# Cross-attention with residual, normalisation and a top-two expert feed-forward layer

A Trainium2 kernel in raw Bass, and a series of changes to it. Each change is traced through the code, then its result is given.

The kernel runs eight attention passes, four groups of heads for each half of the 1024 queries, over 50 full key tiles and a tail of 4 keys. On the safe path the tensor engine writes scores into two three-bank PSUM buffers, the scalar engine turns most tiles into `probs` with `Exp`, and the vector engine evaluates the key tiles listed in `D_PLAN` with a range-reduced polynomial. An Else branch computes the same attention head by head, with a row maximum, when the value in `flag` is zero. The output projection, residual, normalisation, a main feed-forward layer and two gated experts follow, and part of the first half's work is done while the second half's attention still runs. Each engine has its own instruction stream, and counted semaphores order every hand-over between engines and the dependent steps within the vector engine.

## The inputs

The reference program's inputs, by name, type and shape:

~~~text
x: float32 [1, 1024, 128]
ctx_768: float32 [1, 6404, 96]
L0_xattn_Wq: float32 [128, 128]
L0_xattn_bq: float32 [128]
L0_xattn_Wk: float32 [96, 128]
L0_xattn_bk: float32 [128]
L0_xattn_Wv: float32 [96, 128]
L0_xattn_bv: float32 [128]
L0_xattn_Wo: float32 [128, 128]
L0_xattn_bo: float32 [128]
L0_ffn_alpha: float32 []
L0_ffn_w_gate: float32 [128, 8]
L0_ffn_b_gate: float32 [8]
L0_ffn_W1m: float32 [128, 512]
L0_ffn_b1m: float32 [512]
L0_ffn_W2m: float32 [512, 128]
L0_ffn_b2m: float32 [128]
L0_ffn_W1e: float32 [8, 128, 512]
L0_ffn_b1e: float32 [8, 512]
L0_ffn_W2e: float32 [8, 512, 128]
L0_ffn_b2e: float32 [8, 128]
~~~

## The kernel

This version passes the check below. Parts that the changes do not touch are left out, as marked.

~~~python
from contextlib import ExitStack
import concourse.bass as bass
from concourse import mybir
import math
F32, F32R, BF16, I32, U32 = mybir.dt.float32, mybir.dt.float32r, mybir.dt.bfloat16, mybir.dt.int32, mybir.dt.uint32
ALU, ACT, AX = mybir.AluOpType, mybir.ActivationFunctionType, mybir.AxisListType
P = 128
NQ, C, CK, NK = 1024, 128, 96, 6404
H, D = 16, 8
E, HID, TOPK = 8, 512, 2
SCALE = float(D) ** -0.5
CLAMP, EPS = 10000.0, 1e-5
SAFE_RANGE = 60.0
SAFE_SCORE = 0.999 * CLAMP
QT = NQ // P
FULL = NK // P
TAIL = NK - FULL * P
BANK = 512
KCH = -(-NK // BANK)
NHALF = NQ // BANK
GH = 4
NG = H // GH
QUAD = P // GH
PARTS = 2
SLOTS = PARTS * PARTS
assert SLOTS * D == QUAD and GH * QUAD == P
NSEG = 10
SEG_T = FULL // NSEG
SEG_C = SEG_T * P
NSB = 2
CPT = 3
QSCALE = SCALE / (4.0 * math.log(2.0))
ESCALE = 4.0 * math.log(2.0)
V9 = D + 1
VCH = -(-(FULL + 1) // 4)
FFN_LOADS = 10
CTX_AT = [0, 4, 12, 24, 37, FULL]
V_ORDER = [0, KCH // 2] + [c for c in range(1, VCH) if c != KCH // 2]
NPR = 4
BO_BANK = 3 + (KCH - 3) % 3
FLAG_AHEAD = 3
BOUND_AT = 4
CB = HID // P
MIX_BANK = 5
NORM_GAP = 2
EPI_AT = [2, 4, 8, 10, 11, 12, 13]
D_GAP = 6
EPI_BANK = 1
OUT_TILES = [(0, QT // 2), (QT // 2, 3 * QT // 4), (3 * QT // 4, QT)]
ALPHA_COL = C + (E + 1) * CB
assert FULL % NSEG == 0
MAGIC = 1.5 * 2.0 ** 21 + 0.25 * 383
C5 = 1.3595107320097566
R0 = 0.7929909
A1, B1 = 0.17040694762516811, 1.272584845263978
A2, B2 = -1.1993498695574036, 0.7288907538224542
PASSES = [(g, half) for half in range(NHALF) for g in range(NG)]
NP = len(PASSES)
LAST_OF_HALF = [max(p for p, (_, h) in enumerate(PASSES) if h == half) for half in range(NHALF)]
D_PLAN = [
    (0, 49, (22, 26, 30, 33), 46),
    (0, 48, (37, 41, 44, 48), 61),
    (1, 34, (52, 56, 60, 69), 81),
    (1, 49, (73, 76, 80, 84), 97),
    (1, 48, (88, 92, 95, 99), 111),
    (2, 24, (103, 106, 110, 114), 129),
    (2, 34, (118, 122, 132, 136), 148),
    (2, 49, (140, 143, 147, 151), 163),
    (2, 48, (154, 158, 162, 166), 178),
    (3, 29, (170, 173, 177, 181), 191),
    (3, 39, (184, 194, 198, 202), 214),
    (3, 49, (205, 209, 213, 216), 229),
    (3, 48, (220, 224, 228, 232), 244),
    (4, 29, (235, 239, 243, 246), 252),
    (4, 49, (270, 274, 278, 281), 294),
    (4, 48, (285, 289, 292, 296), 309),
    (5, 34, (300, 304, 308, 318), 331),
    (5, 49, (322, 326, 329, 333), 345),
    (5, 48, (337, 340, 344, 348), 361),
    (6, 24, (352, 356, 359, 363), 378),
    (6, 34, (367, 370, 381, 385), 397),
    (6, 49, (388, 392, 396, 400), 412),
    (6, 48, (404, 407, 411, 415), 427),
    (7, 24, (418, 422, 426, 430), 440),
    (7, 39, (434, 443, 447, 450), 463),
    (7, 49, (454, 458, 462, 466), 478),
    (7, 48, (469, 473, 477, 480), 486),
]
DKT = [[kt for p, kt, _, _ in D_PLAN if p == q] for q in range(NP)]
STEPS = [(p, kt) for p in range(NP) for kt in range(FULL + 1) if kt not in DKT[p]]
CHUNKS = [(n, j) for n, (_, kt) in enumerate(STEPS) for j in (range(GH) if kt < FULL else [None])]
NT = len(CHUNKS) // CPT
assert len(CHUNKS) % CPT == 0
STEP_TILE = [max(c for c, (m, _) in enumerate(CHUNKS) if m == n) // CPT for n in range(len(STEPS))]
PASS_END = [max(STEP_TILE[n] for n, (p, _) in enumerate(STEPS) if p == q) for q in range(NP)]
VALUES = sorted([(t, 0, n) for n, t in enumerate(STEP_TILE)] + [(v, 1, d) for d, (_, _, _, v) in enumerate(D_PLAN)])
VALUES_PASS = [STEPS[i][0] if kind == 0 else D_PLAN[i][0] for _, kind, i in VALUES]
VALUES_OF_PASS = [[i for i, q in enumerate(VALUES_PASS) if q == p] for p in range(NP)]
assert VALUES_PASS == sorted(VALUES_PASS)
VALUES_OF_D = {i: n for n, (_, kind, i) in enumerate(VALUES) if kind == 1}
SPARE = sorted([(t, "score", GH * d + j) for d, (_, _, at, _) in enumerate(D_PLAN) for j, t in enumerate(at)]
               + [(PASS_END[p] + NORM_GAP, "tokens", p) for p in range(NP - 1)])
SPARE_OF = {(kind, i): n for n, (_, kind, i) in enumerate(SPARE)}
D_ROWS = [GH * d + j for d in range(len(D_PLAN)) for j in range(GH)]
def values_through(t):
    last = max(CHUNKS[CPT * t + m][0] for m in range(CPT))
    return max(n for n, (_, kind, i) in enumerate(VALUES) if kind == 0 and i == last) + 1
def tile_of_segment(p, s):
    return max(c for c, (n, _) in enumerate(CHUNKS)
               if STEPS[n][0] == p and (STEPS[n][1] < FULL and STEPS[n][1] // SEG_T == s)) // CPT
def spare_of_segment(p, s):
    return max([SPARE_OF["score", GH * d + GH - 1] + 1 for d, (q, kt, _, _) in enumerate(D_PLAN)
                if q == p and kt // SEG_T == s], default=0)
def pass_at(t):
    return min(p for p in range(NP) if t <= PASS_END[p])
def pv_bank(p):
    return p % 2
def seg_cols(s):
    return s * SEG_C, (s + 1) * SEG_C if s < NSEG - 1 else NK
def build(nc, x, ctx, wq, bq, wk, bk, wv, bv, wo, bo, alpha, w_gate, b_gate, w1m, b1m, w2m, b2m,
          w1e, b1e, w2e, b2e, out):
    k_dram = nc.dram_tensor("k_dram", (H, PARTS, D, NK), F32, kind="Internal").ap()
    q_dram = nc.dram_tensor("q_dram", (H, D, PARTS, NQ), F32, kind="Internal").ap()
    with ExitStack() as stack:
        def sb(name, shape, dt=F32):
            return stack.enter_context(nc.sbuf_tensor(name, shape, dt))
        def sem(name):
            return stack.enter_context(nc.semaphore(name))
# ... lines 129 to 209 left out
        ps = [stack.enter_context(nc.psum_tensor(f"ps{i}", [P, CPT * BANK], F32)) for i in range(NSB)]
        po = [stack.enter_context(nc.psum_tensor(f"po{i}", [P, BANK], F32)) for i in range(NHALF)]
        def bank(i, rows=P, cols=BANK):
            return ps[i // CPT][0:rows, i % CPT * BANK:i % CPT * BANK + cols]
        x_in, wk_in, wts_in, wv_in, tail_in, ffn_in = (sem(n) for n in ("x_in", "wk_in", "wts_in", "wv_in", "tail_in", "ffn_in"))
# ... lines 215 to 236 left out
        rows_psum, attention_done = sem("rows_psum"), sem("attention_done")
        attT_psum, attT_ready = sem("attT_psum"), sem("attT_ready")
        gq_ready, gs_psum, gs_copied, gs_shifted, gexp_ready, gpT_psum, gpT_ready, go_done, gfin_psum, gfin_ready = (
            sem(n) for n in ("gq_ready", "gs_psum", "gs_copied", "gs_shifted", "gexp_ready", "gpT_psum", "gpT_ready", "go_done", "gfin_psum", "gfin_ready"))
        y_psum, y_taken, logit_psum, exp_gate, topk_ready, mix_ready, mixb_psum, mixb_taken = (
            sem(n) for n in ("y_psum", "y_taken", "logit_psum", "exp_gate", "topk_ready", "mix_ready", "mixb_psum", "mixb_taken"))
        w2_scaled, hid_psum, hid_ready, ffn2_done, bsum_ready, b1s_ready, rows_taken = (
            sem(n) for n in ("w2_scaled", "hid_psum", "hid_ready", "ffn2_done", "bsum_ready", "b1s_ready", "rows_taken"))
        w1_in, w2_in, b2_in = [sem(f"w1_in{e}") for e in range(TOPK)], [sem(f"w2_in{e}") for e in range(TOPK)], sem("b2_in")
        msum_ready, ffn_psum, res_ready, out_stored = sem("msum_ready"), sem("ffn_psum"), sem("res_ready"), sem("out_stored")
        block = stack.enter_context(nc.Block())
        def store_k(sp, s):
            a, b = seg_cols(s)
            sp.wait_ge(kparts_ready, s + 1)
            for part in range(PARTS):
                sp.dma_start(k_dram[:, part, :, a:b],
                             kparts[:, s % 2, part, 0:b - a].bitcast(F32)).then_inc(kparts_stored[s % 2], 16)
# ... lines 254 to 260 left out
        def load_k_tail(sp):
            sp.wait_ge(kparts_stored[(NSEG - 1) % 2], 16 * PARTS * ((NSEG - 1) // 2 + 1))
            for g in range(NG):
                rows = k_dram[GH * g:GH * (g + 1), :, :, FULL * P:NK].rearrange("j a d n -> (j a d) n")
                sp.dma_start(ktc[:, g, :], rows.unsqueeze(1).broadcast_to([P // PARTS, PARTS, TAIL])).then_inc(ktail_in, 16)
        def load_q(sp, g):
            for j in range(GH):
                rows = q_dram[GH * g + j, :, :, :].rearrange("d r n -> (d r) n")
                sp.dma_start(qst[QUAD * j:QUAD * (j + 1), g, :].bitcast(F32),
                             rows.unsqueeze(0).broadcast_to([PARTS, PARTS * D, NQ])).then_inc(qst_in[g], 16)
        def evac_ctxT(act, c):
            a, b = c * BANK, min((c + 1) * BANK, NK)
            act.wait_ge(ctxT_psum, c + 1)
            act.activation(ctxT[0:CK, a:b], bank(c % 3, CK, b - a), ACT.Copy).then_inc(ctxT_ready, 1)
        def evac_k(act, c):
            a, b = c * BANK, min((c + 1) * BANK, NK)
# ... lines 277 to 279 left out
        def evac_v(act, nth):
            c = V_ORDER[nth]
            n = min(4, FULL + 1 - 4 * c)
            act.wait_ge(v_psum, nth + 1)
            act.activation(v9[:, 4 * c:4 * c + n, :, 0:D], po[nth % 2][:, 0:n * P].rearrange("p (t h d) -> p t h d", h=H, d=D),
                           ACT.Copy).then_inc(v_done, 1)
        def load_expert(engine, e):
            i = engine.value_load(topi[0:1, e:e + 1], min_val=0, max_val=E - 1)
            engine.dma_start(w1s[:, e, :], w1e[bass.ds(i, 1), :, :].rearrange("e d n -> (e d) n")).then_inc(w1_in[e], 16)
            engine.dma_start(w2s[:, e, :, :], w2e[bass.ds(i, 1), :, :].rearrange("e (c p) d -> p (e c) d", p=P)).then_inc(w2_in[e], 16)
            engine.dma_start(b2rows[0:1, 1 + e, :], b2e[bass.ds(i, 1), :]).then_inc(b2_in, 16)
        @block.sync
        def _(sp):
            rows = ctx[0, 0:FULL * P, :].rearrange("(p t) c -> p t c", t=FULL)
            for i, (t0, t1) in enumerate(zip(CTX_AT[:-1], CTX_AT[1:])):
                sp.dma_start(ctx_sb[:, t0:t1, :], rows[:, t0:t1, :]).then_inc(ctx_in[i], 16)
                if i == 0:
                    sp.dma_start(xres[:, :, :], x[0].rearrange("(t p) c -> p t c", p=P)).then_inc(x_in, 16)
            sp.dma_start(ctx_tail[:, :], ctx[0, FULL * P:NK, :]).then_inc(tail_in, 16)
            for b in range(PARTS):
                sp.wait_ge(qparts_ready, b + 1)
                sp.dma_start(q_dram[:, :, b, :], qparts[:, b, :].bitcast(F32)).then_inc(qparts_stored, 16)
            sp.wait_ge(qparts_stored, 16 * PARTS)
            load_q(sp, 0)
            store_k(sp, 0)
            load_k(sp, 0, 0)
            sp.wait_ge(flag_ready, 1)
            safe = sp.value_load(flag[0:1, 0:1], min_val=0, max_val=1)
            with sp.If(safe != 0):
                for s in range(1, NSEG):
                    store_k(sp, s)
                    if s >= 2:
                        load_k(sp, 0, s - 1)
                load_k(sp, 0, NSEG - 1)
                load_k_tail(sp)
                for g in range(1, NG):
                    load_q(sp, g)
                for p in range(1, NP):
                    for s in range(NSEG):
                        sp.wait_ge(scores_ready, tile_of_segment(p - 1, s) + 1)
                        if spare_of_segment(p - 1, s):
                            sp.wait_ge(spare_psum, spare_of_segment(p - 1, s))
                        load_k(sp, p, s)
            with sp.Else():
                sp.wait_ge(kst_in[0], 16)
                sp.wait_ge(qst_in[0], 16 * GH)
            sp.wait_ge(topk_ready, 1)
            load_expert(sp, 0)
            for n, (t0, t1) in enumerate(OUT_TILES):
                sp.wait_ge(res_ready, n + 1)
                sp.dma_start(out[0, t0 * P:t1 * P, :].rearrange("(t p) c -> p t c", p=P), xn[:, t0:t1, :]).then_inc(out_stored, 16)
            sp.wait_ge(out_stored, 16 * len(OUT_TILES))
        @block.gpsimd
        def _(pool):
            pool.memset(ident[:, :], 0.0).then_inc(const_zero, 1)
            pool.memset(ones[:, :], 1.0).then_inc(const_ready, 1)
            pool.memset(hmask[:, :], 1.0).then_inc(const_zero, 1)
            pool.wait_ge(const_zero, 1)
            pool.affine_select(out=ident[:, :], in_=ident[:, :], compare_op=ALU.not_equal, fill=1.0, base=0,
                               pattern=[[-1, P]], channel_multiplier=1).then_inc(const_ready, 1)
            pool.wait_ge(const_zero, 2)
            pool.affine_select(out=hmask[:, :], in_=hmask[:, :], compare_op=ALU.is_ge, fill=0.0, base=0,
                               pattern=[[-D, H]], channel_multiplier=1).then_inc(const_zero, 1)
            pool.wait_ge(const_zero, 3)
            pool.affine_select(out=hmask[:, :], in_=hmask[:, :], compare_op=ALU.is_ge, fill=0.0, base=D - 1,
                               pattern=[[D, H]], channel_multiplier=-1).then_inc(const_ready, 1)
            pool.wait_ge(const_ready, 3)
            pool.memset(region_ctxT[CK:CK + 1, :], 1.0).then_inc(pads_ready, 1)
            pool.wait_ge(pads_ready, 1)
            pool.memset(tailT[:, :], 0.0).then_inc(pads_ready, 1)
            pool.wait_ge(pads_ready, 2)
            pool.memset(ktail[:, :, :].bitcast(F32), 0.0).then_inc(pads_ready, 1)
            for dst, src in ((wv_sb[0:CK, :], wv), (wv_sb[CK:CK + 1, :], bv)):
                pool.dma_start(dst, src).then_inc(wv_in, 16)
            for dst, src in ((bsum[0:1, 0, :], bo), (wo_sb[:, :], wo), (mix[0:1, 3:4], alpha), (wg[:, :], w_gate), (bg[:, :], b_gate),
                             (w1m_sb[:, :], w1m), (w2m_sb[:, :, :], w2m.rearrange("(c p) d -> p c d", p=P)),
                             (b1rows[0:E * CB, :], b1e.rearrange("e (c p) -> (e c) p", p=P)),
                             (b1rows[E * CB:(E + 1) * CB, :], b1m.rearrange("a (c p) -> (a c) p", p=P)),
                             (b2rows[0:1, 0, :], b2m)):
                pool.dma_start(dst, src).then_inc(ffn_in, 16)
            pool.memset(v9[:, :, :, D:V9], 1.0).then_inc(vones_ready, 1)
            pool.memset(vtail[:, :, :], 0.0).then_inc(vones_ready, 1)
            for j in range(GH):
                pool.wait_ge(vones_ready, 2 + j)
                pool.memset(vtail[QUAD * j:QUAD * j + TAIL, :, QUAD * j + D:QUAD * j + V9], 1.0).then_inc(vones_ready, 1)
            pool.wait_ge(vones_ready, 2 + GH)
            pool.memset(powers[:, :], -0.5).then_inc(powers_ready, 1)
            pool.wait_ge(powers_ready, 1)
            pool.memset(euler[:, :], math.e).then_inc(powers_ready, 1)
            pool.wait_ge(powers_ready, 2)
            for n in range(NHALF):
                pool.wait_ge(var_ready, 2 + n)
                r = slice(n * QT // 2, (n + 1) * QT // 2)
                pool.tensor_tensor(rstd[:, 3, r], rstd[:, 0, r], powers[:, 0:QT // 2], ALU.pow).then_inc(std_ready, 1)
            pool.wait_ge(msum_ready, 2)
            pool.tensor_tensor(gate[0:1, 2, :], euler[:, :], gate[0:1, 1, :], ALU.pow).then_inc(exp_gate, 1)
        @block.scalar
        def _(act):
# ... lines 378 to 406 left out
            with act.If(safe != 0):
                for t in range(NT):
                    act.wait_ge(scores_ready, t + 1)
                    if t >= NPR:
                        act.wait_ge(pv_done, values_through(t - NPR))
                    act.activation(probs[:, t % NPR, :], ps[t % NSB][:, :], ACT.Exp, scale=ESCALE).then_inc(exp_ready, 1)
                if D_PLAN:
                    act.wait_ge(d_ready, len(D_PLAN) * GH // 2)
            with act.Else():
                with act.Fori(0, H) as h:
# ... lines 417 to 421 left out
            act.activation(hid[0][:, :, 0:BANK], pre[:, :, :], ACT.Gelu_apprx_tanh).then_inc(main0_ready, 1)
            def hidden(n):
                e, r = (0, CB + n) if n < CB else divmod(n + CB, CB * NHALF)
                half, cb = divmod(r, CB)
                act.wait_ge(hid_psum, n + 1)
                if e == 1 and r == 0:
                    act.wait_ge(b1s_ready, 1)
                if e == 2 and r == 0:
                    act.wait_ge(ffn2_done, 1)
                bias = b1T[:, E * CB + cb:E * CB + cb + 1] if e == 0 else b1s[:, e - 1, cb:cb + 1]
                act.activation(hid[e % 2][:, cb, half * BANK:(half + 1) * BANK], bank(n % 4),
                               ACT.Gelu_apprx_tanh, bias=bias).then_inc(hid_ready, 1)
            act.wait_ge(xnT_psum, 2 * NHALF)
            act.activation(xnT[:, BANK:NQ], bank(4), ACT.Copy, accum_out=msum[:, 1:2]).then_inc(xnT_ready, 1)
            for n in range(CB):
                hidden(n)
            act.wait_ge(topk_ready, 1)
            load_expert(act, 1)
            for n in range(CB, CB + TOPK * CB * NHALF):
                hidden(n)
        @block.vector
        def _(dve):
            v = nc.vector
            def chain(step):
                count = [0]
                def link(ins):
                    count[0] += 1
                    ins.then_inc(step, 1)
                    dve.wait_ge(step, count[0])
                return link
            link = chain(dve_step)
            def statistics(tiles, link):
# ... lines 454 to 460 left out
                if tiles.stop - tiles.start == QT:
                    v.tensor_scalar(rstd[:, 0, r], mv[:, r, 1], EPS, 0.25, ALU.add, ALU.mult).then_inc(var_ready, 1)
                else:
                    v.tensor_scalar(rstd[:, 0, r], mv[:, r, 1], EPS, None, ALU.add).then_inc(var_ready, 1)
            def scale_rows(tiles):
                for t in tiles:
                    v.tensor_scalar(xn[:, t, :], xres[:, t, :], mv[:, t, 0:1], rstd[:, 3, t:t + 1],
                                    ALU.subtract, ALU.mult).then_inc(xn_ready, 1)
            def refine(tiles, link):
                r = slice(tiles.start, tiles.stop)
# ... lines 471 to 479 left out
            dve.wait_ge(wts_in, 48)
            v.tensor_scalar(bqs[:, :], bqc[:, :], QSCALE, None, ALU.mult).then_inc(bqs_ready, 1)
            for n in range(NHALF):
                dve.wait_ge(xnT_psum, n + 1)
                v.tensor_copy(xnT[:, n * BANK:(n + 1) * BANK], po[n][:, :]).then_inc(xnT_ready, 1)
            def range_k(c):
                a, b = c * BANK, min((c + 1) * BANK, NK)
                dve.wait_ge(k_ready, c + 1)
                return v.tensor_reduce(kmax[:, c:c + 1], kT[:, a:b], AX.X, ALU.max, apply_absolute_value=True)
# ... lines 489 to 518 left out
            v.tensor_scalar(bounds[:, 0:H], hmask[:, :], kcol[:, 0:1], SCALE / SAFE_RANGE, ALU.mult, ALU.mult)
            v.tensor_scalar(bounds[:, H:2 * H], hmask[:, :], kcol[:, 2:3], SCALE / SAFE_SCORE, ALU.mult, ALU.mult).then_inc(bounds_ready, 1)
            link(v.tensor_reduce(kcol[:, 3:4], ksum[:, :], AX.X, ALU.add))
            link(v.tensor_tensor(kcol[:, 5:6], kcol[:, 3:4], bkc[:, :], ALU.add))
            v.tensor_scalar(kcol[:, 4:5], kcol[:, 5:6], 0.0, None, ALU.mult).then_inc(bounds_ready, 1)
            dve.wait_ge(rows_psum, 1)
            v.tensor_copy(bob[:, :], bank(BO_BANK)[:, 0:C])
            v.tensor_scalar(mixb[:, 0:1], bank(BO_BANK)[:, ALPHA_COL:ALPHA_COL + 1], 0.1, 1.0, ALU.max, ALU.min)
            v.tensor_copy(b1T[:, :], bank(BO_BANK)[:, C:C + (E + 1) * CB]).then_inc(rows_taken, 1)
            link(v.tensor_scalar(mix[:, 0:1], mix[:, 3:4], 0.1, 1.0, ALU.max, ALU.min))
            link(v.tensor_scalar(gate[0:1, 7, 0:1], mix[:, 0:1], -1.0, 1.0, ALU.mult, ALU.add))
# ... lines 530 to 534 left out
            link(v.tensor_tensor(grow[:, 1:2], grow[:, 0:1], ps[0][0:1, BANK:BANK + 1], ALU.add))
            v.tensor_scalar(flag[:, :], grow[:, 1:2], 1.0, None, ALU.is_lt).then_inc(flag_ready, 1)
            halves = [range(n * QT // 2, (n + 1) * QT // 2) for n in range(NHALF)]
            def residual(n, y, link):
                r = slice(halves[n].start, halves[n].stop)
                dve.wait_ge(y_psum, n + 1)
                v.tensor_tensor(xres[:, r, :], y.rearrange("p (t c) -> p t c", c=C), xres[:, r, :], ALU.add).then_inc(y_taken, 1)
                dve.wait_ge(y_taken, n + 1)
                statistics(halves[n], link)
            def take_first_attT():
                dve.wait_ge(attT_psum, 1)
                v.tensor_copy(attT[:, 0:BANK], po[EPI_BANK][:, :]).then_inc(attT_ready, 1)
            def second_half_residual(link):
                dve.wait_ge(attT_psum, NHALF)
                v.tensor_copy(attT[:, BANK:NQ], bank(4)).then_inc(attT_ready, 1)
                residual(1, bank(5), link)
            def first_half_main(link):
                take_first_attT()
                residual(0, po[EPI_BANK][:, :], link)
                dve.wait_ge(std_ready, 2)
                scale_rows(halves[0])
                dve.wait_ge(xnT_psum, NHALF + 1)
                v.tensor_copy(xnT[:, 0:BANK], po[EPI_BANK][:, :]).then_inc(xnT_ready, 1)
                dve.wait_ge(xnT_ready, NHALF + 1)
                link(v.tensor_reduce(msum[:, 0:1], xnT[:, 0:BANK], AX.X, ALU.add))
                for cb in range(CB):
                    dve.wait_ge(pre_psum, cb + 1)
                    v.tensor_scalar(pre[:, cb, :], po[EPI_BANK][:, :], b1T[:, E * CB + cb:E * CB + cb + 1], None,
                                    ALU.add).then_inc(pre_taken, 1)
            def add_bo(link):
                dve.wait_ge(rows_taken, 1)
                v.tensor_scalar(w2m_sb[:, :, :], w2m_sb[:, :, :], mixb[:, 0:1], None, ALU.mult).then_inc(w2_scaled, 1)
                for t in range(QT):
                    last = v.tensor_tensor(xres[:, t, :], xres[:, t, :], bob[:, :], ALU.add)
                link(last)
            dve.wait_ge(flag_ready, 1)
            safe = dve.value_load(flag[0:1, 0:1], min_val=0, max_val=1)
            with dve.If(safe != 0):
# ... lines 573 to 578 left out
                for j in range(GH):
                    r = slice(QUAD * j, QUAD * (j + 1))
                    v.tensor_copy(vtail[r, :, QUAD * j:QUAD * j + D],
                                  v9[r, FULL, :, 0:D].rearrange("p (g j) d -> p g j d", g=NG)[:, :, j, :]).then_inc(vtail_ready, 1)
                dve.wait_ge(ktail_in, 16 * NG)
                dve.wait_ge(pads_ready, 3)
# ... lines 585 to 587 left out
                def normalise(p, tok):
                    g, half = PASSES[p]
                    tok4 = tok.rearrange("p (t j m) -> p t j m", j=GH, m=QUAD)
                    tiles = slice(halves[half].start, halves[half].stop)
                    n = tiles.stop - tiles.start
                    flink(v.reciprocal(rden[:, tiles, :], tok4[:, :, :, D]))
                    return v.tensor_tensor(att_tok[:, tiles, g * GH * D:(g + 1) * GH * D].rearrange("p t (j d) -> p t j d", j=GH),
                                           tok4[:, :, :, 0:D],
                                           rden[:, tiles, :].unsqueeze(3).broadcast_to([P, n, GH, D]), ALU.mult)
                def take_sums(p):
                    dve.wait_ge(pv_done, VALUES_OF_PASS[p][-1] + 1)
                    v.tensor_copy(oraw[:, p % 2, :], po[pv_bank(p)][:, :]).then_inc(o_taken, 1)
                d_done = [0]
                d_stage = [0] * (len(D_PLAN) * GH // 2)
                d_mark = {}
                def d_count(key, ins):
                    d_done[0] += 1
                    d_mark[key] = d_done[0]
                    ins.then_inc(d_step, 1)
                def split_exponent(c, n):
                    i, m = divmod(c, 2)
                    part = slice(m * BANK, (m + 1) * BANK)
                    src = po[1 - pv_bank(pass_at(SPARE[n][0]))][:, :]
                    dve.wait_ge(spare_psum, n + 1)
                    d_count(("u", c), v.tensor_scalar(du[:, i % 2, part], src, MAGIC, None, ALU.add))
                    pair_until(i - 1, 1 + 3 * m)
                    dve.wait_ge(d_step, d_mark["u", c])
                    v.scalar_tensor_tensor(df[:, i % 2, part], du[:, i % 2, part], MAGIC, src,
                                           ALU.subtract, ALU.subtract).then_inc(spare_taken, 1)
                    pair_until(i - 1, 3 + 3 * m)
                def pair_until(i, stage):
                    if i < 0:
                        return
                    u, f, q = du[:, i % 2, :], df[:, i % 2, :], dq[:, :]
                    d, half = divmod(i, 2)
                    res = dres[:, d % 2, half * 2 * BANK:(half + 1) * 2 * BANK]
                    while d_stage[i] < stage:
                        d_stage[i] += 1
                        if d_stage[i] == 1:
                            dve.wait_ge(d_step, d_mark["u", 2 * i + 1])
                            dve.wait_ge(spare_taken, SPARE_OF["score", 2 * i + 1] + 1)
                            d_count(("e", i), v.tensor_scalar(u.bitcast(U32), u.bitcast(U32), 23, None, ALU.logical_shift_left))
                        elif d_stage[i] == 2:
                            if d >= 2:
                                dve.wait_ge(pv_done, VALUES_OF_D[d - 2] + 1)
                            if half == 0:
                                p, kt, _, _ = D_PLAN[d]
                                heads = slice(GH * PASSES[p][0], GH * (PASSES[p][0] + 1))
                                v.tensor_scalar(vd[:, d % 2, :].rearrange("p (h m) -> p h m", m=V9), v9[:, kt, heads, :],
                                                C5, None, ALU.mult)
                            d_count(("q1", i), v.scalar_tensor_tensor(res, f, A1, f, ALU.add, ALU.mult))
                        elif d_stage[i] == 3:
                            d_count(("q2", i), v.scalar_tensor_tensor(q, f, A2, f, ALU.add, ALU.mult))
                        elif d_stage[i] == 4:
                            dve.wait_ge(d_step, max(d_mark["q1", i], d_mark["e", i]))
                            d_count(("p1", i), v.scalar_tensor_tensor(res, res, B1, u, ALU.add, ALU.mult))
                        elif d_stage[i] == 5:
                            dve.wait_ge(d_step, max(d_mark["p1", i], d_mark["q2", i]))
                            d_count(("p2", i), v.scalar_tensor_tensor(res, q, B2, res, ALU.add, ALU.mult))
                        else:
                            dve.wait_ge(d_step, d_mark["p2", i])
                            v.scalar_tensor_tensor(res, f, R0, res, ALU.subtract, ALU.mult).then_inc(d_ready, 1)
                for n, (_, kind, i) in enumerate(SPARE):
                    if kind == "score":
                        split_exponent(i, n)
                        if n + 1 == len(SPARE) or SPARE[n + 1][1] != "score" or SPARE[n + 1][0] > SPARE[n][0] + D_GAP:
                            pair_until((i + 1) // 2 - 1, 6)
                    else:
                        take_sums(i)
                        dve.wait_ge(spare_psum, n + 1)
                        ins = normalise(i, po[1 - pv_bank(i + 1)][:, :])
                        ins.then_inc(spare_taken, 1)
                        if i == LAST_OF_HALF[0]:
                            first_half_main(flink)
                take_sums(NP - 1)
                dve.wait_ge(tok_psum, 1)
                normalise(NP - 1, bank(0)).then_inc(attention_done, NHALF)
                second_half_residual(flink)
            with dve.Else():
                glink = chain(gen_step)
                glink(v.memset(gen[:, :], 0.0))
                dve.wait_ge(vones_ready, 2 + GH)
                dve.wait_ge(kst_in[0], 16)
                dve.wait_ge(v_done, VCH)
                add_bo(glink)
                glink(v.tensor_scalar(kT[:, :], kT[:, :], bkc[:, 0:1], None, ALU.add))
                with dve.Fori(0, H) as h:
                    with dve.Fori(0, QT) as t:
                        nth = h * QT + t
                        v.tensor_scalar(qm[:, :], qT[:, bass.ds(t * P, P)], hmask[:, bass.ds(h, 1)], None, ALU.mult).then_inc(gq_ready, 1)
                        for c in range(KCH):
                            a, b = c * BANK, min((c + 1) * BANK, NK)
# ... lines 680 to 682 left out
                        def lstep(ins, n):
                            ins.then_inc(gen_loop_step, 1)
                            dve.wait_ge(gen_loop_step, nth * 8 + n)
# ... lines 686 to 690 left out
                        lstep(v.tensor_reduce(gen[:, 4:5], srow[:, :], AX.X, ALU.max), 6)
                        v.tensor_scalar(gen[:, 1:2], gen[:, 4:5], -1.0, None, ALU.mult).then_inc(gs_shifted, 1)
                        for kt in range(FULL + 1):
                            rows = P if kt < FULL else TAIL
# ... lines 695 to 705 left out
                glink(v.tensor_scalar(gen[:, 7:8], po[0][:, 0:1], 0.5, None, ALU.is_gt))
                glink(v.tensor_scalar(vmean[:, 1, :].bitcast(U32), ones[:, :], gen[:, 7:8], None, ALU.mult))
                for t in range(QT):
                    last = v.copy_predicated(att_tok[:, t, :], vmean[:, 1, :].bitcast(U32), vmean[:, 0, :])
                last.then_inc(attention_done, NHALF)
                first_half_main(glink)
                second_half_residual(glink)
            tlink = chain(tail_step)
            dve.wait_ge(std_ready, 3)
            scale_rows(halves[1])
            dve.wait_ge(xnT_ready, 2 * NHALF)
            v.tensor_tensor(msum[:, 2:3], msum[:, 0:1], msum[:, 1:2], ALU.add).then_inc(msum_ready, 1)
            dve.wait_ge(logit_psum, 1)
            dve.wait_ge(ffn_in, 16 * FFN_LOADS)
            tlink(v.scalar_tensor_tensor(gate[0:1, 0, :], po[1][0:1, 0:E], 1.0 / NQ, bg[:, :], ALU.mult, ALU.add))
            tlink(v.tensor_reduce(gate[0:1, 4, 0:1], gate[0:1, 0, :], AX.X, ALU.max))
            v.tensor_scalar(gate[0:1, 1, :], gate[0:1, 0, :], gate[0:1, 4, 0:1], None, ALU.subtract).then_inc(msum_ready, 1)
            dve.wait_ge(exp_gate, 1)
            tlink(v.tensor_reduce(gate[0:1, 3, 0:1], gate[0:1, 2, :], AX.X, ALU.add))
            tlink(v.reciprocal(gate[0:1, 4, 1:2], gate[0:1, 3, 0:1]))
            tlink(v.tensor_scalar(gate[0:1, 5, :], gate[0:1, 2, :], gate[0:1, 4, 1:2], None, ALU.mult))
            tlink(v.max(gate[0:1, 6, :], gate[0:1, 5, :]))
            v.max_index(topi[:, :], gate[0:1, 6, :], gate[0:1, 5, :]).then_inc(topk_ready, 1)
            tlink(v.tensor_tensor(gate[0:1, 4, 2:3], gate[0:1, 6, 0:1], gate[0:1, 6, 1:2], ALU.add))
            tlink(v.reciprocal(gate[0:1, 4, 3:4], gate[0:1, 4, 2:3]))
            v.tensor_scalar(mix[0:1, 1:3], gate[0:1, 6, 0:TOPK], gate[0:1, 4, 3:4], gate[0:1, 7, 0:1], ALU.mult, ALU.mult).then_inc(mix_ready, 1)
            dve.wait_ge(topk_ready, 1)
            for e in range(TOPK):
                i = dve.value_load(topi[0:1, e:e + 1], min_val=0, max_val=E - 1)
                last = v.tensor_copy(b1s[:, e, :], b1T[:, bass.ds(i * CB, CB)])
            last.then_inc(b1s_ready, 1)
            dve.wait_ge(mixb_psum, 1)
            v.tensor_copy(mixb[:, 1:3], bank(MIX_BANK)[:, 0:TOPK]).then_inc(mixb_taken, 1)
            dve.wait_ge(mixb_taken, 1)
            for e in range(TOPK):
                dve.wait_ge(w2_in[e], 16)
                v.tensor_scalar(w2s[:, e, :, :], w2s[:, e, :, :], mixb[:, 1 + e:2 + e], None, ALU.mult).then_inc(w2_scaled, 1)
            dve.wait_ge(mix_ready, 1)
            dve.wait_ge(b2_in, 16 * TOPK)
            tlink(v.tensor_scalar(bsum[0:1, 1, :], b2rows[0:1, 0, :], mix[0:1, 0:1], None, ALU.mult))
            tlink(v.scalar_tensor_tensor(bsum[0:1, 2, :], b2rows[0:1, 1, :], mix[0:1, 1:2], bsum[0:1, 1, :], ALU.mult, ALU.add))
            v.scalar_tensor_tensor(bsum[0:1, 0, :], b2rows[0:1, 2, :], mix[0:1, 2:3], bsum[0:1, 2, :], ALU.mult, ALU.add).then_inc(bsum_ready, 1)
            dve.wait_ge(bsumb_psum, 1)
            for n in range(NHALF):
                r = slice(halves[n].start, halves[n].stop)
# ... lines 751 to 758 left out
        def _(pe):
# ... lines 760 to 773 left out
            def project_k(c):
                a, b = c * BANK, min((c + 1) * BANK, NK)
                pe.wait_ge(ctxT_ready, c + 1)
                if c >= 3:
                    pe.wait_ge(k_ready, c - 2)
                mm(bank(3 + c % 3, P, b - a), wk_sb[:, :], ctxT[0:CK, a:b], start=True, stop=True).then_inc(k_psum, 1)
            def project_v(nth):
                c = V_ORDER[nth]
# ... lines 782 to 819 left out
            for c in range(VCH):
                if c == VCH - FLAG_AHEAD:
                    pe.wait_ge(rows_taken, 1)
                    pe.wait_ge(flag_ready, 1)
                    safe = pe.value_load(flag[0:1, 0:1], min_val=0, max_val=1)
# ... lines 825 to 830 left out
                if c == BOUND_AT + 4:
                    pe.wait_ge(gcol_ready, 1)
                    mm(ps[0][0:1, 0:2 * H], gcol[:, 1:2], ident[0:2 * H, 0:2 * H], start=True, stop=True)
                    mm(ps[0][0:1, BANK:BANK + 1], kcol[:, 4:5], ones[:, 0:1], start=True, stop=True).then_inc(grow_psum, 1)
            def att_transpose(n, dst):
                for i, t in enumerate(range(n * QT // 2, (n + 1) * QT // 2)):
                    last = tr(dst[:, i * P:(i + 1) * P], att_tok[:, t, :], ident[:, :])
                last.then_inc(attT_psum, 1)
            def project_out(n, dst):
                pe.wait_ge(attT_ready, n + 1)
                for i, t in enumerate(range(n * QT // 2, (n + 1) * QT // 2)):
                    last = mm(dst[:, i * P:(i + 1) * P], attT[:, t * P:(t + 1) * P], wo_sb[:, :], start=True, stop=True)
                last.then_inc(y_psum, 1)
            def xn_transpose(n, dst):
                pe.wait_ge(xn_ready, QT + (n + 1) * QT // 2)
                for i, t in enumerate(range(n * QT // 2, (n + 1) * QT // 2)):
                    last = tr(dst[:, i * P:(i + 1) * P], xn[:, t, :], ident[:, :])
                last.then_inc(xnT_psum, 1)
            def first_main(cb):
                if cb == 0:
                    pe.wait_ge(xnT_ready, NHALF + 1)
                else:
                    pe.wait_ge(pre_taken, cb)
                mm(po[EPI_BANK][:, :], w1m_sb[:, cb * P:(cb + 1) * P], xnT[:, 0:BANK], start=True, stop=True).then_inc(pre_psum, 1)
            with pe.If(safe != 0):
# ... lines 856 to 895 left out
                def values_step(n):
# ... lines 897 to 916 left out
                    else:
                        if kind == 1:
                            pe.wait_ge(d_ready, 2 * (i + 1))
                        for j in range(GH):
# ... lines 921 to 926 left out
                            last = mm(dst[QUAD * j:QUAD * j + V9, :], w, src,
                                      start=first, stop=last_one, skip_group_check=True)
                    last.then_inc(pv_done, 1)
                pe.wait_ge(v_done, VCH)
                pe.wait_ge(vones_ready, 1)
# ... lines 932 to 951 left out
                        if at == t:
                            values_step(n)
                pe.wait_ge(o_taken, NP)
                for a in range(QT // 2):
                    last = tr(bank(0)[:, a * P:(a + 1) * P], oraw[:, (NP - 1) % 2, a * P:(a + 1) * P], ident[:, :])
                last.then_inc(tok_psum, 1)
                pe.wait_ge(attention_done, NHALF)
                att_transpose(1, bank(4))
                project_out(1, bank(5))
            with pe.Else():
                with pe.Fori(0, H) as h:
                    with pe.Fori(0, QT) as t:
                        nth = h * QT + t
                        pe.wait_ge(gq_ready, nth + 1)
                        for c in range(KCH):
# ... lines 967 to 984 left out
                last.then_inc(gfin_psum, 1)
                pe.wait_ge(attention_done, NHALF)
                att_transpose(0, po[EPI_BANK])
                project_out(0, po[EPI_BANK])
                xn_transpose(0, po[EPI_BANK])
                for cb in range(CB):
                    first_main(cb)
                att_transpose(1, bank(4))
                project_out(1, bank(5))
            def first_layer(e, steps):
                for r in steps:
                    n = e * CB * NHALF + r - CB
                    half, cb = divmod(r, CB)
                    if n >= 4:
                        pe.wait_ge(hid_ready, n - 3)
                    w = w1m_sb[:, cb * P:(cb + 1) * P] if e == 0 else w1s[:, e - 1, cb * P:(cb + 1) * P]
                    mm(bank(n % 4), w,
                       xnT[:, half * BANK:(half + 1) * BANK], start=True, stop=True).then_inc(hid_psum, 1)
            def ffn_sum(t):
                n = max(n for n, (t0, _) in enumerate(OUT_TILES) if t0 <= t)
                a = t - OUT_TILES[n][0]
                return [po[0], po[1], bank(4)][n][:, a * P:(a + 1) * P], a == 0
            def second_layer(e, half):
                if e == 0 and half == 0:
                    pe.wait_ge(main0_ready, 1)
                else:
                    pe.wait_ge(hid_ready, e * CB * NHALF + CB * half)
                pe.wait_ge(w2_scaled, e + 1)
                w2 = w2m_sb if e == 0 else w2s[:, e - 1, :, :]
                for t in range(half * QT // 2, (half + 1) * QT // 2):
                    dst, first = ffn_sum(t)
                    for cb in range(CB):
                        last = mm(dst, hid[e % 2][:, cb, t * P:(t + 1) * P], w2[:, cb, :],
                                  start=(e == 0 and cb == 0 and first), stop=(e == TOPK and cb == CB - 1), skip_group_check=True)
                    if e == TOPK and any(t == t1 - 1 for _, t1 in OUT_TILES):
                        last.then_inc(ffn_psum, 1)
                if e < TOPK and half == 1:
                    last.then_inc(ffn2_done, 1)
            second_layer(0, 0)
            xn_transpose(1, bank(4))
# ... lines 1025 to 1027 left out
            mm(po[1][0:1, 0:E], msum[:, 2:3], wg[:, :], start=True, stop=True).then_inc(logit_psum, 1)
            first_layer(0, range(CB + 1, CB * NHALF))
            pe.wait_ge(msum_ready, 2)
            second_layer(0, 1)
            pe.wait_ge(mix_ready, 1)
            mm(bank(MIX_BANK)[:, 0:TOPK], ones[0:1, :], mix[0:1, 1:3], start=True, stop=True).then_inc(mixb_psum, 1)
            pe.wait_ge(w1_in[0], 16)
            first_layer(1, range(CB * NHALF))
            pe.wait_ge(mixb_taken, 1)
            pe.wait_ge(bsum_ready, 1)
            mm(bank(MIX_BANK)[:, P:2 * P], ones[0:1, :], bsum[0:1, 0, :], start=True, stop=True).then_inc(bsumb_psum, 1)
            pe.wait_ge(w1_in[1], 16)
            first_layer(2, range(CB * NHALF))
            for e in range(1, TOPK + 1):
                for half in range(NHALF):
                    second_layer(e, half)
_OUT = ((1, NQ, C), "float32")
def kernel(x, ctx_768, L0_xattn_Wq, L0_xattn_bq, L0_xattn_Wk, L0_xattn_bk, L0_xattn_Wv, L0_xattn_bv, L0_xattn_Wo,
# ... lines 1046 to 1060 left out
    for name, value in shaped.items():
        a = np.ascontiguousarray(value)
        arrays[f"in_{name}"] = a
        aps[name] = nc.dram_tensor(f"in_{name}", a.shape, mybir.dt.from_np(a.dtype), kind="ExternalInput").ap()
    shape, dtype = _OUT
    out = nc.dram_tensor("result", shape, mybir.dt.from_np(np.dtype(dtype)), kind="ExternalOutput").ap()
# ... lines 1067 to 1070 left out
~~~

## The check

Each version is built for the chip and then run in the instruction-level simulator with its race detector on. The run must end, and the outputs must be finite and agree with the reference within bounds. A version can fail by a data race (a PSUM bank conflict among them), a semaphore race, a deadlock, NaN or inf, wrong values, a read of memory that it has not written, or a refusal by the build. The simulator fills memory that was never written with NaN and refuses most reads of bytes that still belong to an earlier tile.

## Change 1, to the kernel above

~~~diff
--- before.py
+++ after.py
@@ -955,9 +955,6 @@
                 for a in range(QT // 2):
                     last = tr(bank(0)[:, a * P:(a + 1) * P], oraw[:, (NP - 1) % 2, a * P:(a + 1) * P], ident[:, :])
                 last.then_inc(tok_psum, 1)
-                pe.wait_ge(attention_done, NHALF)
-                att_transpose(1, bank(4))
-                project_out(1, bank(5))
             with pe.Else():
                 with pe.Fori(0, H) as h:
                     with pe.Fori(0, QT) as t:
@@ -989,8 +986,9 @@
                 xn_transpose(0, po[EPI_BANK])
                 for cb in range(CB):
                     first_main(cb)
-                att_transpose(1, bank(4))
-                project_out(1, bank(5))
+            pe.wait_ge(attention_done, NHALF)
+            att_transpose(1, bank(4))
+            project_out(1, bank(5))
             def first_layer(e, steps):
                 for r in steps:
                     n = e * CB * NHALF + r - CB
~~~

Both branches of the tensor engine give up their second-half `att_transpose` and `project_out`, which are issued once after the If/Else behind a wait on `attention_done`. Two things are to be checked: whether each path issues these calls exactly once and after the last write of `att_tok`, and whether earlier uses of `bank(4)` and `bank(5)` on either path have ended before they are rewritten.

On the safe path `normalise(NP - 1, bank(0)).then_inc(attention_done, NHALF)` is the last write of `att_tok` and adds 2 at once. On the Else path the last of eight `copy_predicated` writes adds the same 2. The moved block awaits 2, and neither branch keeps a call with n = 1. Each path therefore issues the pair once, behind the finished tokens, and the vector engine's waits for 2 on `attT_psum` and `y_psum` are met.

In the If branch the removed lines stood last, after `last.then_inc(tok_psum, 1)`. They now come directly after the branch, so the tensor engine passes the same waits, `pe.wait_ge(o_taken, NP)` among them, before it writes either bank. In the Else branch the pair also stood last. Between that branch's own wait on `attention_done` and the moved calls, `att_transpose(0, ...)`, `project_out(0, ...)`, `xn_transpose(0, ...)` and `first_main` write only `po[EPI_BANK]`. On both paths the same waits as before stand between earlier uses of `bank(4)` and `bank(5)` and the moved writes.

Verdict: it passes the check.

Result: the version passed the check.

## Change 2, on top of change 1

~~~diff
--- before.py
+++ after.py
@@ -240,9 +240,8 @@
             sem(n) for n in ("gq_ready", "gs_psum", "gs_copied", "gs_shifted", "gexp_ready", "gpT_psum", "gpT_ready", "go_done", "gfin_psum", "gfin_ready"))
         y_psum, y_taken, logit_psum, exp_gate, topk_ready, mix_ready, mixb_psum, mixb_taken = (
             sem(n) for n in ("y_psum", "y_taken", "logit_psum", "exp_gate", "topk_ready", "mix_ready", "mixb_psum", "mixb_taken"))
-        w2_scaled, hid_psum, hid_ready, ffn2_done, bsum_ready, b1s_ready, rows_taken = (
-            sem(n) for n in ("w2_scaled", "hid_psum", "hid_ready", "ffn2_done", "bsum_ready", "b1s_ready", "rows_taken"))
-        w1_in, w2_in, b2_in = [sem(f"w1_in{e}") for e in range(TOPK)], [sem(f"w2_in{e}") for e in range(TOPK)], sem("b2_in")
+        experts_in, w2_scaled, hid_psum, hid_ready, ffn2_done, bsum_ready, b1s_ready, rows_taken = (
+            sem(n) for n in ("experts_in", "w2_scaled", "hid_psum", "hid_ready", "ffn2_done", "bsum_ready", "b1s_ready", "rows_taken"))
         msum_ready, ffn_psum, res_ready, out_stored = sem("msum_ready"), sem("ffn_psum"), sem("res_ready"), sem("out_stored")
         block = stack.enter_context(nc.Block())
         def store_k(sp, s):
@@ -283,11 +282,6 @@
             act.wait_ge(v_psum, nth + 1)
             act.activation(v9[:, 4 * c:4 * c + n, :, 0:D], po[nth % 2][:, 0:n * P].rearrange("p (t h d) -> p t h d", h=H, d=D),
                            ACT.Copy).then_inc(v_done, 1)
-        def load_expert(engine, e):
-            i = engine.value_load(topi[0:1, e:e + 1], min_val=0, max_val=E - 1)
-            engine.dma_start(w1s[:, e, :], w1e[bass.ds(i, 1), :, :].rearrange("e d n -> (e d) n")).then_inc(w1_in[e], 16)
-            engine.dma_start(w2s[:, e, :, :], w2e[bass.ds(i, 1), :, :].rearrange("e (c p) d -> p (e c) d", p=P)).then_inc(w2_in[e], 16)
-            engine.dma_start(b2rows[0:1, 1 + e, :], b2e[bass.ds(i, 1), :]).then_inc(b2_in, 16)
         @block.sync
         def _(sp):
             rows = ctx[0, 0:FULL * P, :].rearrange("(p t) c -> p t c", t=FULL)
@@ -324,7 +318,11 @@
                 sp.wait_ge(kst_in[0], 16)
                 sp.wait_ge(qst_in[0], 16 * GH)
             sp.wait_ge(topk_ready, 1)
-            load_expert(sp, 0)
+            for e in range(TOPK):
+                i = sp.value_load(topi[0:1, e:e + 1], min_val=0, max_val=E - 1)
+                sp.dma_start(w1s[:, e, :], w1e[bass.ds(i, 1), :, :].rearrange("e d n -> (e d) n")).then_inc(experts_in, 16)
+                sp.dma_start(w2s[:, e, :, :], w2e[bass.ds(i, 1), :, :].rearrange("e (c p) d -> p (e c) d", p=P)).then_inc(experts_in, 16)
+                sp.dma_start(b2rows[0:1, 1 + e, :], b2e[bass.ds(i, 1), :]).then_inc(experts_in, 16)
             for n, (t0, t1) in enumerate(OUT_TILES):
                 sp.wait_ge(res_ready, n + 1)
                 sp.dma_start(out[0, t0 * P:t1 * P, :].rearrange("(t p) c -> p t c", p=P), xn[:, t0:t1, :]).then_inc(out_stored, 16)
@@ -433,11 +431,7 @@
                                ACT.Gelu_apprx_tanh, bias=bias).then_inc(hid_ready, 1)
             act.wait_ge(xnT_psum, 2 * NHALF)
             act.activation(xnT[:, BANK:NQ], bank(4), ACT.Copy, accum_out=msum[:, 1:2]).then_inc(xnT_ready, 1)
-            for n in range(CB):
-                hidden(n)
-            act.wait_ge(topk_ready, 1)
-            load_expert(act, 1)
-            for n in range(CB, CB + TOPK * CB * NHALF):
+            for n in range(CB + TOPK * CB * NHALF):
                 hidden(n)
         @block.vector
         def _(dve):
@@ -544,10 +538,6 @@
             def take_first_attT():
                 dve.wait_ge(attT_psum, 1)
                 v.tensor_copy(attT[:, 0:BANK], po[EPI_BANK][:, :]).then_inc(attT_ready, 1)
-            def second_half_residual(link):
-                dve.wait_ge(attT_psum, NHALF)
-                v.tensor_copy(attT[:, BANK:NQ], bank(4)).then_inc(attT_ready, 1)
-                residual(1, bank(5), link)
             def first_half_main(link):
                 take_first_attT()
                 residual(0, po[EPI_BANK][:, :], link)
@@ -662,7 +652,6 @@
                 take_sums(NP - 1)
                 dve.wait_ge(tok_psum, 1)
                 normalise(NP - 1, bank(0)).then_inc(attention_done, NHALF)
-                second_half_residual(flink)
             with dve.Else():
                 glink = chain(gen_step)
                 glink(v.memset(gen[:, :], 0.0))
@@ -709,8 +698,10 @@
                     last = v.copy_predicated(att_tok[:, t, :], vmean[:, 1, :].bitcast(U32), vmean[:, 0, :])
                 last.then_inc(attention_done, NHALF)
                 first_half_main(glink)
-                second_half_residual(glink)
             tlink = chain(tail_step)
+            dve.wait_ge(attT_psum, NHALF)
+            v.tensor_copy(attT[:, BANK:NQ], bank(4)).then_inc(attT_ready, 1)
+            residual(1, bank(5), tlink)
             dve.wait_ge(std_ready, 3)
             scale_rows(halves[1])
             dve.wait_ge(xnT_ready, 2 * NHALF)
@@ -737,11 +728,10 @@
             dve.wait_ge(mixb_psum, 1)
             v.tensor_copy(mixb[:, 1:3], bank(MIX_BANK)[:, 0:TOPK]).then_inc(mixb_taken, 1)
             dve.wait_ge(mixb_taken, 1)
+            dve.wait_ge(experts_in, 16 * 3 * TOPK)
             for e in range(TOPK):
-                dve.wait_ge(w2_in[e], 16)
                 v.tensor_scalar(w2s[:, e, :, :], w2s[:, e, :, :], mixb[:, 1 + e:2 + e], None, ALU.mult).then_inc(w2_scaled, 1)
             dve.wait_ge(mix_ready, 1)
-            dve.wait_ge(b2_in, 16 * TOPK)
             tlink(v.tensor_scalar(bsum[0:1, 1, :], b2rows[0:1, 0, :], mix[0:1, 0:1], None, ALU.mult))
             tlink(v.scalar_tensor_tensor(bsum[0:1, 2, :], b2rows[0:1, 1, :], mix[0:1, 1:2], bsum[0:1, 1, :], ALU.mult, ALU.add))
             v.scalar_tensor_tensor(bsum[0:1, 0, :], b2rows[0:1, 2, :], mix[0:1, 2:3], bsum[0:1, 2, :], ALU.mult, ALU.add).then_inc(bsum_ready, 1)
@@ -1029,12 +1019,12 @@
             second_layer(0, 1)
             pe.wait_ge(mix_ready, 1)
             mm(bank(MIX_BANK)[:, 0:TOPK], ones[0:1, :], mix[0:1, 1:3], start=True, stop=True).then_inc(mixb_psum, 1)
-            pe.wait_ge(w1_in[0], 16)
+            pe.wait_ge(experts_in, 16 * 3 * TOPK)
+            pe.wait_ge(b1s_ready, 1)
             first_layer(1, range(CB * NHALF))
             pe.wait_ge(mixb_taken, 1)
             pe.wait_ge(bsum_ready, 1)
             mm(bank(MIX_BANK)[:, P:2 * P], ones[0:1, :], bsum[0:1, 0, :], start=True, stop=True).then_inc(bsumb_psum, 1)
-            pe.wait_ge(w1_in[1], 16)
             first_layer(2, range(CB * NHALF))
             for e in range(1, TOPK + 1):
                 for half in range(NHALF):
~~~

All expert loads move to the sync queue under one semaphore, `experts_in`, and the second-half residual moves into the vector engine's shared tail. Two things are to be checked: whether every reader of `w1s`, `w2s` and `b2rows` is ordered behind all loads counted in `experts_in`, and whether each path runs `residual(1, bank(5), tlink)` exactly once with `tail_step` counted from zero.

The sync queue issues three loads for each of two experts, each adding 16, so `experts_in` ends at 96, and `16 * 3 * TOPK` is 96. The Trainium skill, "DMA: Bandwidth & Descriptors", says that only the full count shows that all data has landed; both waits ask for it. The tensor engine waits before `first_layer(1, ...)` reads `w1s`. The vector engine waits before it scales `w2s`, and its `b2rows` reads follow in its stream. `second_layer` reads `w2s` behind `w2_scaled` 2 and 3. No circle arises: the matmul raising `mixb_psum` precedes the tensor engine's new waits, and `b1s_ready` is raised before the vector engine awaits `mixb_psum`.

Both branches lose `second_half_residual`, and each runs `first_half_main` once, taking `y_taken` to 1. The shared `residual(1, bank(5), tlink)` runs once, raises it to 2 and awaits 2. `chain(tail_step)` starts its count at zero before that call, and the later `tlink` steps continue it, so counts and increments agree on either path.

Verdict: it passes the check.

Result: the version passed the check.

## Change 3, on top of change 2

~~~diff
--- before.py
+++ after.py
@@ -58,33 +58,6 @@
 NP = len(PASSES)
 LAST_OF_HALF = [max(p for p, (_, h) in enumerate(PASSES) if h == half) for half in range(NHALF)]
 D_PLAN = [
-    (0, 49, (22, 26, 30, 33), 46),
-    (0, 48, (37, 41, 44, 48), 61),
-    (1, 34, (52, 56, 60, 69), 81),
-    (1, 49, (73, 76, 80, 84), 97),
-    (1, 48, (88, 92, 95, 99), 111),
-    (2, 24, (103, 106, 110, 114), 129),
-    (2, 34, (118, 122, 132, 136), 148),
-    (2, 49, (140, 143, 147, 151), 163),
-    (2, 48, (154, 158, 162, 166), 178),
-    (3, 29, (170, 173, 177, 181), 191),
-    (3, 39, (184, 194, 198, 202), 214),
-    (3, 49, (205, 209, 213, 216), 229),
-    (3, 48, (220, 224, 228, 232), 244),
-    (4, 29, (235, 239, 243, 246), 252),
-    (4, 49, (270, 274, 278, 281), 294),
-    (4, 48, (285, 289, 292, 296), 309),
-    (5, 34, (300, 304, 308, 318), 331),
-    (5, 49, (322, 326, 329, 333), 345),
-    (5, 48, (337, 340, 344, 348), 361),
-    (6, 24, (352, 356, 359, 363), 378),
-    (6, 34, (367, 370, 381, 385), 397),
-    (6, 49, (388, 392, 396, 400), 412),
-    (6, 48, (404, 407, 411, 415), 427),
-    (7, 24, (418, 422, 426, 430), 440),
-    (7, 39, (434, 443, 447, 450), 463),
-    (7, 49, (454, 458, 462, 466), 478),
-    (7, 48, (469, 473, 477, 480), 486),
 ]
 DKT = [[kt for p, kt, _, _ in D_PLAN if p == q] for q in range(NP)]
 STEPS = [(p, kt) for p in range(NP) for kt in range(FULL + 1) if kt not in DKT[p]]
@@ -598,6 +571,13 @@
                     i, m = divmod(c, 2)
                     part = slice(m * BANK, (m + 1) * BANK)
                     src = po[1 - pv_bank(pass_at(SPARE[n][0]))][:, :]
+                    if c % GH == 0:
+                        d = c // GH
+                        p, kt, _, _ = D_PLAN[d]
+                        if d >= 2:
+                            dve.wait_ge(pv_done, VALUES_OF_D[d - 2] + 1)
+                        heads = slice(GH * PASSES[p][0], GH * (PASSES[p][0] + 1))
+                        v.tensor_scalar(vd[:, d % 2, :].rearrange("p (h m) -> p h m", m=V9), v9[:, kt, heads, :], C5, None, ALU.mult)
                     dve.wait_ge(spare_psum, n + 1)
                     d_count(("u", c), v.tensor_scalar(du[:, i % 2, part], src, MAGIC, None, ALU.add))
                     pair_until(i - 1, 1 + 3 * m)
@@ -620,11 +600,6 @@
                         elif d_stage[i] == 2:
                             if d >= 2:
                                 dve.wait_ge(pv_done, VALUES_OF_D[d - 2] + 1)
-                            if half == 0:
-                                p, kt, _, _ = D_PLAN[d]
-                                heads = slice(GH * PASSES[p][0], GH * (PASSES[p][0] + 1))
-                                v.tensor_scalar(vd[:, d % 2, :].rearrange("p (h m) -> p h m", m=V9), v9[:, kt, heads, :],
-                                                C5, None, ALU.mult)
                             d_count(("q1", i), v.scalar_tensor_tensor(res, f, A1, f, ALU.add, ALU.mult))
                         elif d_stage[i] == 3:
                             d_count(("q2", i), v.scalar_tensor_tensor(q, f, A2, f, ALU.add, ALU.mult))
@@ -640,7 +615,7 @@
                 for n, (_, kind, i) in enumerate(SPARE):
                     if kind == "score":
                         split_exponent(i, n)
-                        if n + 1 == len(SPARE) or SPARE[n + 1][1] != "score" or SPARE[n + 1][0] > SPARE[n][0] + D_GAP:
+                        if n + 1 == len(SPARE) or SPARE[n + 1][0] > SPARE[n][0] + D_GAP:
                             pair_until((i + 1) // 2 - 1, 6)
                     else:
                         take_sums(i)
~~~

`D_PLAN` is emptied, the scaling into `vd` moves from `pair_until` to `split_exponent`, and the test for a following non-score entry is dropped. Two things are to be checked: whether `len(CHUNKS)` is a multiple of `CPT` with `STEPS` covering every key tile, and whether the waits on `spare_psum`, `pv_done` and `d_ready` are satisfiable when `SPARE` holds only "tokens" entries.

`FULL` is 50, and with every entry of `DKT` empty `STEPS` holds 8 × 51 = 408 steps, key tiles 0 to 50 in each pass. A pass gives 50 × 4 + 1 = 201 chunks, so there are 1608 = 3 × 536. The assertion holds, no key tile is missing, and pass p ends at tile 67(p + 1) − 1.

`SPARE` keeps seven "tokens" entries, each `NORM_GAP` = 2 tiles after its pass; the last is at tile 470, below `NT` = 536. `take_sums(p)` awaits `pv_done` 51(p + 1). All 408 value steps raise it by one, and those of a pass are consecutive in `VALUES`. The loop then asks `spare_psum` for 1 to 7, one step for each entry as in the kernel above, and the edit leaves the lines that raise it unchanged. `spare_of_segment` returns its default 0, so the sync queue skips its wait on that semaphore.

`if D_PLAN:` drops the scalar engine's wait on `d_ready`, and `if kind == 1:` is never true on the tensor engine. The moved `vd` scaling and the shorter test belong to "score" entries only, so neither runs.

Verdict: it passes the check.

Result: the version passed the check.

## Change 4, to the kernel above

~~~diff
--- before.py
+++ after.py
@@ -58,33 +58,6 @@
 NP = len(PASSES)
 LAST_OF_HALF = [max(p for p, (_, h) in enumerate(PASSES) if h == half) for half in range(NHALF)]
 D_PLAN = [
-    (0, 49, (22, 26, 30, 33), 46),
-    (0, 48, (37, 41, 44, 48), 61),
-    (1, 34, (52, 56, 60, 69), 81),
-    (1, 49, (73, 76, 80, 84), 97),
-    (1, 48, (88, 92, 95, 99), 111),
-    (2, 24, (103, 106, 110, 114), 129),
-    (2, 34, (118, 122, 132, 136), 148),
-    (2, 49, (140, 143, 147, 151), 163),
-    (2, 48, (154, 158, 162, 166), 178),
-    (3, 29, (170, 173, 177, 181), 191),
-    (3, 39, (184, 194, 198, 202), 214),
-    (3, 49, (205, 209, 213, 216), 229),
-    (3, 48, (220, 224, 228, 232), 244),
-    (4, 29, (235, 239, 243, 246), 252),
-    (4, 49, (270, 274, 278, 281), 294),
-    (4, 48, (285, 289, 292, 296), 309),
-    (5, 34, (300, 304, 308, 318), 331),
-    (5, 49, (322, 326, 329, 333), 345),
-    (5, 48, (337, 340, 344, 348), 361),
-    (6, 24, (352, 356, 359, 363), 378),
-    (6, 34, (367, 370, 381, 385), 397),
-    (6, 49, (388, 392, 396, 400), 412),
-    (6, 48, (404, 407, 411, 415), 427),
-    (7, 24, (418, 422, 426, 430), 440),
-    (7, 39, (434, 443, 447, 450), 463),
-    (7, 49, (454, 458, 462, 466), 478),
-    (7, 48, (469, 473, 477, 480), 486),
 ]
 DKT = [[kt for p, kt, _, _ in D_PLAN if p == q] for q in range(NP)]
 STEPS = [(p, kt) for p in range(NP) for kt in range(FULL + 1) if kt not in DKT[p]]
~~~

`D_PLAN` is emptied, so that all key tiles go through the scalar engine's `Exp`, and nothing else is edited. Two things are to be checked: whether the tables derived from `D_PLAN`, with the assertion on `len(CHUNKS)` and `CPT`, are valid for an empty list, and whether `take_sums` and `normalise` see matching `pv_done` and `spare_psum` counts without any "score" entries.

The one printed `max` that can see an empty sequence, in `spare_of_segment`, carries `default=0`; those over the steps find 51 entries for each of 8 passes and five key tiles for each segment. `VALUES_OF_D` is an empty dictionary, `d_stage` an empty list, and `VALUES` lists the 408 steps in order. Chunks number 8 × 201 = 1608 = 3 × 536, so the tables and the assertion are valid.

Only "tokens" entries remain, so index n in `SPARE` equals the pass i. `take_sums(i)` awaits `pv_done` 51(i + 1), the pass's last value step, and copies `po[pv_bank(i)]`. The loop then awaits `spare_psum` i + 1, one step for each entry as before, and `normalise` reads `po[1 - pv_bank(i + 1)]`, the same bank. `take_sums(NP - 1)` awaits 408 and brings `o_taken` to 8, which `pe.wait_ge(o_taken, NP)` needs.

For tile t the scalar engine awaits a step that shares tile t − 4. Four chunks span at most two tiles, so that step ends by tile t − 3. That wait looks only backwards, and one `Exp` weights every key.

Verdict: it passes the check.

Result: the version passed the check.

## Change 5, on top of change 2

~~~diff
--- before.py
+++ after.py
@@ -620,11 +620,6 @@
                         elif d_stage[i] == 2:
                             if d >= 2:
                                 dve.wait_ge(pv_done, VALUES_OF_D[d - 2] + 1)
-                            if half == 0:
-                                p, kt, _, _ = D_PLAN[d]
-                                heads = slice(GH * PASSES[p][0], GH * (PASSES[p][0] + 1))
-                                v.tensor_scalar(vd[:, d % 2, :].rearrange("p (h m) -> p h m", m=V9), v9[:, kt, heads, :],
-                                                C5, None, ALU.mult)
                             d_count(("q1", i), v.scalar_tensor_tensor(res, f, A1, f, ALU.add, ALU.mult))
                         elif d_stage[i] == 3:
                             d_count(("q2", i), v.scalar_tensor_tensor(q, f, A2, f, ALU.add, ALU.mult))
@@ -640,7 +635,7 @@
                 for n, (_, kind, i) in enumerate(SPARE):
                     if kind == "score":
                         split_exponent(i, n)
-                        if n + 1 == len(SPARE) or SPARE[n + 1][1] != "score" or SPARE[n + 1][0] > SPARE[n][0] + D_GAP:
+                        if n + 1 == len(SPARE) or SPARE[n + 1][0] > SPARE[n][0] + D_GAP:
                             pair_until((i + 1) // 2 - 1, 6)
                     else:
                         take_sums(i)
~~~

The scaling of `v9` into `vd` is deleted from `pair_until`, and a following "tokens" entry alone no longer makes the loop over `SPARE` finish the pending pair. Two things are to be checked: whether every `vd` slot that `values_step` uses holds the scaled values, and whether `d_ready` can reach each count the tensor engine awaits while the vector engine is in `first_half_main`.

`vd` has two slots, chosen by `d % 2`, and the only printed write of either is the deleted `v.tensor_scalar(vd[:, d % 2, :]...` at stage 2. `D_PLAN` keeps 27 entries. The first has its value step at tile 46, where the tensor engine awaits `d_ready` 2. Pairs 0 and 1 still run all six stages, the second finishing with the score entry at tile 41, so the wait is met and `values_step` reads slot 0 of `vd`. Those bytes were never written. A chip would weight the key tile with leftover SBUF contents.

The second place holds another fault. `PASS_END[3]` is 250, so the "tokens" entry is at tile 252, and the score entry before it is at 246. The test 252 > 246 + `D_GAP` is false, so pair 27 is pending when the loop enters `first_half_main`, which never raises `d_ready`. The count is 27, while `D_PLAN[13]` needs 28 at tile 252. The read of `vd` at tile 46 comes first.

Verdict: it reads memory that it has not written, or goes out of bounds.

Result: the version read memory that it had not written, or went out of bounds.

~~~text
RuntimeError: Attempt to read data for sbuf tensor vd (id: 61) accessed memory that's uninitialized
~~~
